# Spreading the input loads, output stores and matrix lookup over three DMA-issuing engines, with x cut one half per pair

A Trainium2 kernel in raw Bass, reviewed for correctness before it was run.

## The reference

~~~python
import numpy as np
import jax
import jax.numpy as jnp
def _softmax(x, axis=-1):
    return jax.nn.softmax(x, axis=axis)
def _gelu(x):
    return jax.nn.gelu(x, approximate=True)
def _silu(x):
    return jax.nn.silu(x)
def _sigmoid(x):
    return jax.nn.sigmoid(x)
def _layernorm(x, axis=-1, eps=1e-05):
    m = jnp.mean(x, axis=axis, keepdims=True)
    v = jnp.var(x, axis=axis, keepdims=True)
    return (x - m) / jnp.sqrt(v + eps)
def _scatter_add(tgt, idx, src, axis=0):
    return tgt.at[idx].add(src)
def _segment_sum(src, seg, n):
    return jax.ops.segment_sum(src, seg, n)
kernel_name = 'mk_cond_resid_d1_seqx_r2_a8e0ed'
def setup_inputs(seed: int=0):
    np.random.seed(seed)
    _w = jnp.asarray
    def _rec_inputs():
        import jax
        import jax.numpy as jnp
        _rk = jax.random.key(seed)
        x = -0.0001546 + 1 * jax.random.normal(jax.random.fold_in(_rk, 1), (8, 512, 512), jnp.float32)
        _lenS = 512 - jax.random.randint(jax.random.fold_in(_rk, 7), (8,), 0, max(1, 512 // 4) + 1, jnp.int32)
        _lenS2 = 512 - jax.random.randint(jax.random.fold_in(_rk, 8), (8,), 0, max(1, 512 // 4) + 1, jnp.int32)
        itok_B_1_98 = jax.random.randint(jax.random.fold_in(_rk, 11), (8,), 1, 99, jnp.int32)
        return (x, itok_B_1_98)
    x, itok_B_1_98 = _rec_inputs()
    def _L0_cond_setup():
        import jax, jax.numpy as jnp
        import numpy as np
        B = 128
        D = 512
        K = 100
        key = jax.random.key(seed)
        kx, kt, ks = jax.random.split(key, 3)
        x = jax.random.normal(kx, (B, D, D), dtype=jnp.float32)
        T = jax.random.normal(kt, (K, D, D), dtype=jnp.float32)
        fwd_steps = jax.random.randint(ks, (B,), 1, K + 1, dtype=jnp.int64)
        return {'x': x, 'fwd_steps': fwd_steps, 'T': T}
    _L0_cond_all = _L0_cond_setup()
    _L0_cond_in = {k: v for k, v in _L0_cond_all.items() if k in ('T',)}
    del _L0_cond_all
    return {'x': x, 'itok_B_1_98': itok_B_1_98, 'L0_cond_T': _L0_cond_in['T']}
def reference(x, itok_B_1_98, L0_cond_T):
    import jax
    import jax.numpy as jnp
    def _L0_cond_ref(x, fwd_steps, T):
        import jax, jax.numpy as jnp
        import numpy as np
        B = 128
        D = 512
        K = 100
        Tb = T[fwd_steps - 1]
        return jnp.einsum('bij,bjk->bik', Tb, x)
    x = x + _L0_cond_ref(x, itok_B_1_98, L0_cond_T)
    return x
_drawn_inputs = setup_inputs
def setup_inputs(seed=0):
    import zlib
    import numpy as np
    out = dict(_drawn_inputs(seed))
    spreads = {}
    factors = {}
    for name, (base, spread) in spreads.items():
        noise = np.random.default_rng([zlib.crc32(name.encode()), seed]).standard_normal(out[name].shape)
        drawn = base * np.exp(spread * noise) if base else spread * noise
        out[name] = jnp.asarray(drawn.astype(out[name].dtype))
    for name, factor in factors.items():
        out[name] = (out[name] * factor).astype(out[name].dtype)
    return out
~~~

## The kernel before

This version passed the check below.

~~~python
import concourse.bass as bass
from concourse import mybir
from contextlib import ExitStack
def cond_resid(nc, x, itok, T, out):
    fp32 = mybir.dt.float32
    fp32r = mybir.dt.float32r
    ALU = mybir.AluOpType
    COPY = mybir.ActivationFunctionType.Copy
    B, D, _ = x.shape
    K = T.shape[0]
    P = 128
    N = D // P
    Q = 32
    G = P // Q
    UNITS = B * N
    PAIRS = UNITS // 2
    X_SLOTS, T_SLOTS, X_SETS, T_SETS, OUT_SLOTS = 4, 2, 3, 4, 2
    RADIX = 4096.0
    LEAN = 1.0 - 0.5 / RADIX
    WARM = 6
    x_part = x.rearrange("b (g u c) k -> b g c u k", g=G, c=Q)
    out_part = out.rearrange("b (g u c) k -> b g c u k", g=G, c=Q)
    T_part = T.rearrange("t (m n q) (g c) -> t g q m n c", n=N, q=Q, g=G)
    itok_row = itok.rearrange("(a b) -> a b", a=1)
    ctx = ExitStack()
    with ctx:
        sb = lambda name, shape, dt: ctx.enter_context(nc.sbuf_tensor(name, shape, dt))
        ps = lambda name, shape: ctx.enter_context(nc.psum_tensor(name, shape, fp32))
        sem = lambda name: ctx.enter_context(nc.semaphore(name))
        x_sb = [sb(f"x_sb{s}", [P, N, D], fp32) for s in range(X_SLOTS)]
        first_T = sb("first_T", [P, G, P], fp32)
        T_sb = [sb(f"T_sb{s}", [P, G, N, P], fp32) for s in range(T_SLOTS)]
        xH = [sb(f"xH{s}", [P, N, D], fp32r) for s in range(X_SETS)]
        xL = [sb(f"xL{s}", [P, N, D], fp32r) for s in range(X_SETS)]
        xD = [sb(f"xD{s}", [P, N, D], fp32r) for s in range(X_SETS)]
        TH_r = [sb(f"TH_r{s}", [P, 2, N, P], fp32r) for s in range(T_SETS)]
        TL = [sb(f"TL{s}", [P, 2, N, P], fp32r) for s in range(T_SETS)]
        TD_r = [sb(f"TD_r{s}", [P, 2, N, P], fp32r) for s in range(T_SETS)]
        out_sb = [sb(f"out_sb{s}", [P, N, D], fp32) for s in range(OUT_SLOTS)]
        eye = sb("eye", [P, P], fp32)
        turned = ps("turned", [P, 2, N, P])
        xH_copy = ps("xH_copy", [P, 2, D])
        same = [ps(f"same{i}", [P, D]) for i in range(2)]
        diff = [ps(f"diff{i}", [P, D]) for i in range(2)]
        eye_step = sem("eye_step")
        x_loaded = [sem(f"x_loaded{s}") for s in range(X_SLOTS)]
        first_T_loaded = sem("first_T_loaded")
        T_loaded = [sem(f"T_loaded{s}") for s in range(T_SLOTS)]
        turned_ready = sem("turned_ready")
        TH_ready = sem("TH_ready")
        TL_ready = sem("TL_ready")
        TD_ready = sem("TD_ready")
        xH_ready = sem("xH_ready")
        xH_copied = sem("xH_copied")
        first_xL_ready = [sem(f"first_xL_ready{n}") for n in range(N)]
        xL_ready = sem("xL_ready")
        xD_ready = sem("xD_ready")
        same_ready = sem("same_ready")
        seeded = sem("seeded")
        diff_ready = sem("diff_ready")
        sum_ready = sem("sum_ready")
        stored = [sem(f"stored{s}") for s in range(OUT_SLOTS)]
        last_stored = sem("last_stored")
        block = ctx.enter_context(nc.Block())
        def T_pairs(k):
            return [p for p in ([1, 2] if k == 0 else [k + 2]) if p < PAIRS]
        def x_halves(k):
            return [h for h in ([2, 3] if k == 0 else [k + 3]) if h < 2 * B]
        def half(tiles, h):
            return tiles[h // 2 % X_SETS][:, 2 * (h % 2):2 * (h % 2) + 2]
        def load_x(eng, b, g):
            s = b % X_SLOTS
            eng.dma_start(x_sb[s][g * Q:(g + 1) * Q], x_part[b, g]).then_inc(x_loaded[s], 16)
        def store(eng, b, g, tiles, done):
            eng.dma_start(out_part[b, g, :, tiles], out_sb[b % OUT_SLOTS][g * Q:(g + 1) * Q, tiles]).then_inc(done, 16)
        @block.sync
        def _(sp):
            def matrix(b):
                t = sp.value_load(itok_row[0:1, bass.ds(b, 1)]) - 1
                t = t + (t < 0) * K
                t = t * (t > 0)
                t = t + (t > K - 1) * (K - 1 - t)
                return sp.snap(t, min_val=0, max_val=K - 1)
            def load_T(t, b, g):
                sp.dma_start(T_sb[b % T_SLOTS][g * Q:(g + 1) * Q],
                             T_part[bass.ds(t, 1), g].rearrange("a q m n c -> (a q) m n c")
                             ).then_inc(T_loaded[b % T_SLOTS], 16)
            t = matrix(0)
            for g in range(G):
                sp.dma_start(first_T[g * Q:(g + 1) * Q],
                             T_part[bass.ds(t, 1), g, :, :, 0].rearrange("a q m c -> (a q) m c")
                             ).then_inc(first_T_loaded, 16)
            for g in range(G):
                load_T(t, 0, g)
            for g in range(G):
                load_x(sp, 1, g)
            t = matrix(1)
            for g in range(G):
                load_T(t, 1, g)
            for b in range(2, X_SLOTS):
                for g in range(G):
                    load_x(sp, b, g)
            for b in range(B):
                if b + T_SLOTS < B:
                    t = matrix(b + T_SLOTS)
                    sp.wait_ge(turned_ready, (b + 1) * N)
                    for g in range(G):
                        load_T(t, b + T_SLOTS, g)
                if b < B - 1:
                    sp.wait_ge(sum_ready, (b + 1) * N)
                    for g in range(G):
                        store(sp, b, g, slice(0, N), stored[b % OUT_SLOTS])
                    if b + X_SLOTS < B:
                        for g in range(G):
                            load_x(sp, b + X_SLOTS, g)
            sp.wait_ge(sum_ready, UNITS - 1)
            for g in range(G):
                store(sp, B - 1, g, slice(0, N - 1), last_stored)
            sp.wait_ge(sum_ready, UNITS)
            for g in range(G // 2):
                store(sp, B - 1, g, slice(N - 1, N), last_stored)
            sp.wait_ge(last_stored, 16 * 2 * G)
            for s in range(OUT_SLOTS):
                sp.wait_ge(stored[s], 16 * G * ((B - 2 - s) // OUT_SLOTS + 1))
        @block.scalar
        def _(act):
            def cut_x(b, u):
                act.wait_ge(x_loaded[b % X_SLOTS], 16 * G)
                nc.scalar.activation(xH[0][:, u], x_sb[0][:, u], COPY, scale=LEAN).then_inc(xH_ready, 1)
            def cut_x_half(h):
                b = h // 2
                act.wait_ge(x_loaded[b % X_SLOTS], 16 * G * (b // X_SLOTS + 1))
                if b >= X_SETS:
                    act.wait_ge(same_ready, (b - X_SETS + 1) * N)
                i = 2 * (h % 2)
                nc.scalar.activation(half(xH, h), x_sb[b % X_SLOTS][:, i:i + 2], COPY, scale=LEAN).then_inc(xH_ready, 2)
            def copy_xH_half(h):
                act.wait_ge(xH_ready, 2 * h + 2)
                if h > 2:
                    act.wait_ge(xD_ready, 2 * h)
                nc.scalar.activation(xH_copy[:], half(xH, h).bitcast(fp32), COPY).then_inc(xH_copied, 2)
            def cut_T(U):
                act.wait_ge(turned_ready, U + 1)
                nc.scalar.activation(TH_r[U // 2][:, U % 2], turned[:, U % 2], COPY, scale=LEAN / RADIX).then_inc(TH_ready, 1)
            def cut_T_pair(p):
                act.wait_ge(turned_ready, 2 * p + 2)
                if p >= T_SETS:
                    act.wait_ge(same_ready, 2 * (p - T_SETS) + 2)
                    act.wait_ge(TD_ready, 2 * (p - T_SETS) + 2)
                nc.scalar.activation(TH_r[p % T_SETS][:], turned[:], COPY, scale=LEAN / RADIX).then_inc(TH_ready, 2)
            def seed(U):
                act.wait_ge(same_ready, U + 1)
                if U >= 2:
                    act.wait_ge(sum_ready, U - 1)
                nc.scalar.activation(diff[U % 2][:], same[U % 2][:], COPY, scale=-(RADIX + 1.0)).then_inc(seeded, 1)
            for g in range(G):
                load_x(act, 0, g)
            cut_x(0, 0)
            cut_x(0, 1)
            cut_T(0)
            cut_x(0, 2)
            cut_x(0, 3)
            cut_T(1)
            for k in range(PAIRS):
                seed(2 * k)
                for p in T_pairs(k)[:1]:
                    cut_T_pair(p)
                for h in x_halves(k)[:1]:
                    cut_x_half(h)
                seed(2 * k + 1)
                for h in x_halves(k)[:1]:
                    copy_xH_half(h)
                for p in T_pairs(k)[1:]:
                    cut_T_pair(p)
                for h in x_halves(k)[1:]:
                    cut_x_half(h)
                    copy_xH_half(h)
            act.wait_ge(sum_ready, UNITS)
            for g in range(G // 2, G):
                store(act, B - 1, g, slice(N - 1, N), last_stored)
        @block.gpsimd
        def _(pool):
            nc.gpsimd.memset(eye[:], 0.0).then_inc(eye_step, 1)
            pool.wait_ge(eye_step, 1)
            nc.gpsimd.affine_select(out=eye[:], in_=eye[:], compare_op=ALU.not_equal, fill=1.0,
                                    base=0, pattern=[[-1, P]], channel_multiplier=1).then_inc(eye_step, 1)
            def first_xL(u):
                pool.wait_ge(xH_ready, u + 1)
                nc.gpsimd.tensor_tensor(xL[0][:, u], x_sb[0][:, u], xH[0][:, u].bitcast(fp32), ALU.subtract
                                        ).then_inc(first_xL_ready[u], 1)
            def cut_x_half(h):
                b, i = h // 2, 2 * (h % 2)
                pool.wait_ge(xH_ready, 2 * h + 2)
                nc.gpsimd.tensor_tensor(half(xL, h), x_sb[b % X_SLOTS][:, i:i + 2], half(xH, h).bitcast(fp32),
                                        ALU.subtract).then_inc(xL_ready, 2)
            def cut_T(U):
                pool.wait_ge(TL_ready, U + 1)
                nc.gpsimd.tensor_tensor(TD_r[U // 2][:, U % 2], TH_r[U // 2][:, U % 2].bitcast(fp32),
                                        TL[U // 2][:, U % 2].bitcast(fp32), ALU.subtract).then_inc(TD_ready, 1)
            def cut_T_pair(p):
                s = p % T_SETS
                pool.wait_ge(TL_ready, 2 * p + 2)
                if p >= T_SETS:
                    pool.wait_ge(diff_ready, 2 * (p - T_SETS) + 2)
                nc.gpsimd.tensor_tensor(TD_r[s][:], TH_r[s][:].bitcast(fp32), TL[s][:].bitcast(fp32), ALU.subtract
                                        ).then_inc(TD_ready, 2)
            for u in (0, 2, 3):
                first_xL(u)
            cut_T(0)
            cut_T(1)
            for k in range(PAIRS):
                for h in x_halves(k)[:1]:
                    cut_x_half(h)
                for p in T_pairs(k)[:1]:
                    cut_T_pair(p)
                for h in x_halves(k)[1:]:
                    cut_x_half(h)
                for p in T_pairs(k)[1:]:
                    cut_T_pair(p)
        @block.vector
        def _(dve):
            def first_xL(u):
                dve.wait_ge(xH_ready, u + 1)
                nc.vector.tensor_tensor(xL[0][:, u], x_sb[0][:, u], xH[0][:, u].bitcast(fp32), ALU.subtract
                                        ).then_inc(first_xL_ready[u], 1)
            def first_xD(u):
                dve.wait_ge(first_xL_ready[u], 1)
                nc.vector.scalar_tensor_tensor(xD[0][:, u], xL[0][:, u].bitcast(fp32), -RADIX,
                                               xH[0][:, u].bitcast(fp32), ALU.mult, ALU.add).then_inc(xD_ready, 1)
            def cut_x_half(h):
                dve.wait_ge(xL_ready, 2 * h - N + 2)
                dve.wait_ge(xH_copied, 2 * h - N + 2)
                if h // 2 >= X_SETS:
                    dve.wait_ge(diff_ready, (h // 2 - X_SETS + 1) * N)
                nc.vector.scalar_tensor_tensor(half(xD, h), half(xL, h).bitcast(fp32), -RADIX, xH_copy[:],
                                               ALU.mult, ALU.add).then_inc(xD_ready, 2)
            def turn(U):
                b, n = U // N, U % N
                if U == 0:
                    dve.wait_ge(first_T_loaded, 16 * G)
                    rows = first_T[:]
                else:
                    dve.wait_ge(T_loaded[b % T_SLOTS], 16 * G * (b // T_SLOTS + 1))
                    rows = T_sb[b % T_SLOTS][:, :, n]
                if U >= 2:
                    dve.wait_ge(TL_ready, U - 1)
                nc.vector.transpose(turned[:, U % 2].rearrange("p u (m q) -> p m u q", q=Q),
                                    rows.rearrange("p m (u c) -> p m u c", c=Q)).then_inc(turned_ready, 1)
            def cut_T(U):
                dve.wait_ge(TH_ready, U + 1)
                nc.vector.scalar_tensor_tensor(TL[U // 2][:, U % 2], TH_r[U // 2][:, U % 2].bitcast(fp32), -RADIX,
                                               turned[:, U % 2], ALU.mult, ALU.add).then_inc(TL_ready, 1)
            def cut_T_pair(p):
                s = p % T_SETS
                dve.wait_ge(TH_ready, 2 * p + 2)
                nc.vector.scalar_tensor_tensor(TL[s][:], TH_r[s][:].bitcast(fp32), -RADIX, turned[:],
                                               ALU.mult, ALU.add).then_inc(TL_ready, 2)
            def sum_up(U):
                b, n = U // N, U % N
                dve.wait_ge(diff_ready, U + 1)
                if n == 0 and b >= OUT_SLOTS:
                    dve.wait_ge(stored[b % OUT_SLOTS], 16 * G * (b // OUT_SLOTS))
                nc.vector.tensor_tensor(out_sb[b % OUT_SLOTS][:, n], x_sb[b % X_SLOTS][:, n], diff[U % 2][:],
                                        ALU.subtract).then_inc(sum_ready, 1)
            turn(0)
            first_xL(1)
            cut_T(0)
            first_xD(1)
            first_xD(0)
            turn(1)
            cut_T(1)
            first_xD(2)
            first_xD(3)
            for k in range(PAIRS):
                for p in T_pairs(k)[:1]:
                    turn(2 * p)
                    turn(2 * p + 1)
                if k:
                    sum_up(2 * k - 1)
                for p in T_pairs(k)[:1]:
                    cut_T_pair(p)
                sum_up(2 * k)
                for h in x_halves(k)[:1]:
                    cut_x_half(h)
                for p in T_pairs(k)[1:]:
                    turn(2 * p)
                    turn(2 * p + 1)
                    cut_T_pair(p)
                for h in x_halves(k)[1:]:
                    cut_x_half(h)
            sum_up(UNITS - 1)
        @block.tensor
        def _(pe):
            def warm_up():
                for i in range(2):
                    for j in range(N):
                        nc.tensor.matmul(diff[i][:, j * P:(j + 1) * P], eye[:], eye[:], start=(j == 0), stop=(j == N - 1))
                for _ in range(WARM):
                    nc.tensor.matmul(same[1][:, 0:P], eye[:], eye[:], start=True, stop=True)
            def multiply_same(U):
                b, n = U // N, U % N
                p, i, s = U // 2 % T_SETS, U % 2, b % X_SETS
                if U >= 2:
                    pe.wait_ge(seeded, U - 1)
                pe.wait_ge(TH_ready, U + 1)
                for j in range(N):
                    if n == 0:
                        pe.wait_ge(xH_ready, b * N + j + 1)
                    nc.tensor.matmul(same[U % 2][:], TH_r[p][:, i, j], xH[s][:, j], start=(j == 0), stop=False)
                pe.wait_ge(TL_ready, U + 1)
                for j in range(N):
                    if n == 0 and b == 0:
                        pe.wait_ge(first_xL_ready[j], 1)
                    elif n == 0:
                        pe.wait_ge(xL_ready, (b - 1) * N + j + 1)
                    done = nc.tensor.matmul(same[U % 2][:], TL[p][:, i, j], xL[s][:, j], start=False, stop=(j == N - 1))
                done.then_inc(same_ready, 1)
            def multiply_diff(U):
                b, n = U // N, U % N
                p, i, s = U // 2 % T_SETS, U % 2, b % X_SETS
                pe.wait_ge(seeded, U + 1)
                pe.wait_ge(TD_ready, U + 1)
                for j in range(N):
                    if n == 0:
                        pe.wait_ge(xD_ready, max(2, b * N + j + 1))
                    done = nc.tensor.matmul(diff[U % 2][:], TD_r[p][:, i, j], xD[s][:, j], start=False,
                                            stop=(j == N - 1), skip_group_check=True)
                done.then_inc(diff_ready, 1)
            pe.wait_ge(eye_step, 2)
            warm_up()
            for U in range(UNITS):
                multiply_same(U)
                if U:
                    multiply_diff(U - 1)
            multiply_diff(UNITS - 1)
def kernel(x, itok_B_1_98, L0_cond_T):
    import numpy as np
    import concourse.bacc as bacc
    from concourse.bass_utils import run_bass_kernel_spmd
    nc = bacc.Bacc("TRN2", target_bir_lowering=False, num_devices=1)
    arrays, args = {}, []
    for name, a in (("x", x), ("itok", itok_B_1_98), ("T", L0_cond_T)):
        arrays[name] = np.ascontiguousarray(a)
        args.append(nc.dram_tensor(name, arrays[name].shape, mybir.dt.from_np(arrays[name].dtype),
                                   kind="ExternalInput").ap())
    out = nc.dram_tensor("out", arrays["x"].shape, mybir.dt.float32, kind="ExternalOutput").ap()
    cond_resid(nc, *args, out)
    return run_bass_kernel_spmd(nc, [arrays], core_ids=[0]).results[0]["out"]
~~~

## The change

The change shortens the start and evens out DMA issue. The first x tile arrives from the Activation and Pool queues, the first T matrix from SP and Activation, and later x loads move to Activation, two partition groups per pair. Stores are split between SP (groups 0 and 1) and Activation (groups 2 and 3). The x splitting now runs two halves ahead (`[k + 2]`) in every trip, so the first trip no longer does double work.

~~~diff
--- before.py
+++ after.py
@@ -44,8 +44,10 @@
         diff = [ps(f"diff{i}", [P, D]) for i in range(2)]
         eye_step = sem("eye_step")
         x_loaded = [sem(f"x_loaded{s}") for s in range(X_SLOTS)]
         first_T_loaded = sem("first_T_loaded")
+        first_x_loaded = sem("first_x_loaded")
+        first_x_by_pool = sem("first_x_by_pool")
         T_loaded = [sem(f"T_loaded{s}") for s in range(T_SLOTS)]
         turned_ready = sem("turned_ready")
         TH_ready = sem("TH_ready")
         TL_ready = sem("TL_ready")
@@ -64,73 +66,66 @@
         block = ctx.enter_context(nc.Block())
         def T_pairs(k):
             return [p for p in ([1, 2] if k == 0 else [k + 2]) if p < PAIRS]
         def x_halves(k):
-            return [h for h in ([2, 3] if k == 0 else [k + 3]) if h < 2 * B]
+            return [h for h in [k + 2] if h < 2 * B]
         def half(tiles, h):
             return tiles[h // 2 % X_SETS][:, 2 * (h % 2):2 * (h % 2) + 2]
-        def load_x(eng, b, g):
-            s = b % X_SLOTS
-            eng.dma_start(x_sb[s][g * Q:(g + 1) * Q], x_part[b, g]).then_inc(x_loaded[s], 16)
+        def load_x(eng, b, g, done):
+            eng.dma_start(x_sb[b % X_SLOTS][g * Q:(g + 1) * Q], x_part[b, g]).then_inc(done, 16)
+        def load_first_T(eng, t, g):
+            eng.dma_start(first_T[g * Q:(g + 1) * Q], T_part[bass.ds(t, 1), g, :, :, 0].rearrange("a q m c -> (a q) m c")
+                          ).then_inc(first_T_loaded, 16)
+        def load_T(eng, t, b, g):
+            eng.dma_start(T_sb[b % T_SLOTS][g * Q:(g + 1) * Q],
+                          T_part[bass.ds(t, 1), g].rearrange("a q m n c -> (a q) m n c")
+                          ).then_inc(T_loaded[b % T_SLOTS], 16)
         def store(eng, b, g, tiles, done):
             eng.dma_start(out_part[b, g, :, tiles], out_sb[b % OUT_SLOTS][g * Q:(g + 1) * Q, tiles]).then_inc(done, 16)
+        def matrix(eng, b):
+            t = eng.value_load(itok_row[0:1, bass.ds(b, 1)]) - 1
+            t = t + (t < 0) * K
+            t = t * (t > 0)
+            t = t + (t > K - 1) * (K - 1 - t)
+            return eng.snap(t, min_val=0, max_val=K - 1)
         @block.sync
         def _(sp):
-            def matrix(b):
-                t = sp.value_load(itok_row[0:1, bass.ds(b, 1)]) - 1
-                t = t + (t < 0) * K
-                t = t * (t > 0)
-                t = t + (t > K - 1) * (K - 1 - t)
-                return sp.snap(t, min_val=0, max_val=K - 1)
-            def load_T(t, b, g):
-                sp.dma_start(T_sb[b % T_SLOTS][g * Q:(g + 1) * Q],
-                             T_part[bass.ds(t, 1), g].rearrange("a q m n c -> (a q) m n c")
-                             ).then_inc(T_loaded[b % T_SLOTS], 16)
-            t = matrix(0)
+            t = matrix(sp, 0)
+            for g in (0, 1):
+                load_first_T(sp, t, g)
+            for g in (0, 1):
+                load_T(sp, t, 0, g)
+            t = matrix(sp, 1)
             for g in range(G):
-                sp.dma_start(first_T[g * Q:(g + 1) * Q],
-                             T_part[bass.ds(t, 1), g, :, :, 0].rearrange("a q m c -> (a q) m c")
-                             ).then_inc(first_T_loaded, 16)
-            for g in range(G):
-                load_T(t, 0, g)
-            for g in range(G):
-                load_x(sp, 1, g)
-            t = matrix(1)
-            for g in range(G):
-                load_T(t, 1, g)
-            for b in range(2, X_SLOTS):
-                for g in range(G):
-                    load_x(sp, b, g)
+                load_T(sp, t, 1, g)
             for b in range(B):
-                if b + T_SLOTS < B:
-                    t = matrix(b + T_SLOTS)
+                if b + 2 < B:
+                    t = matrix(sp, b + 2)
                     sp.wait_ge(turned_ready, (b + 1) * N)
                     for g in range(G):
-                        load_T(t, b + T_SLOTS, g)
+                        load_T(sp, t, b + 2, g)
                 if b < B - 1:
                     sp.wait_ge(sum_ready, (b + 1) * N)
-                    for g in range(G):
+                    for g in (0, 1):
                         store(sp, b, g, slice(0, N), stored[b % OUT_SLOTS])
-                    if b + X_SLOTS < B:
-                        for g in range(G):
-                            load_x(sp, b + X_SLOTS, g)
             sp.wait_ge(sum_ready, UNITS - 1)
-            for g in range(G):
+            for g in (0, 1):
                 store(sp, B - 1, g, slice(0, N - 1), last_stored)
             sp.wait_ge(sum_ready, UNITS)
-            for g in range(G // 2):
+            for g in (0, 1):
                 store(sp, B - 1, g, slice(N - 1, N), last_stored)
             sp.wait_ge(last_stored, 16 * 2 * G)
             for s in range(OUT_SLOTS):
                 sp.wait_ge(stored[s], 16 * G * ((B - 2 - s) // OUT_SLOTS + 1))
         @block.scalar
         def _(act):
             def cut_x(b, u):
-                act.wait_ge(x_loaded[b % X_SLOTS], 16 * G)
+                act.wait_ge(first_x_loaded, 32)
+                act.wait_ge(first_x_by_pool, 32)
                 nc.scalar.activation(xH[0][:, u], x_sb[0][:, u], COPY, scale=LEAN).then_inc(xH_ready, 1)
             def cut_x_half(h):
                 b = h // 2
-                act.wait_ge(x_loaded[b % X_SLOTS], 16 * G * (b // X_SLOTS + 1))
+                act.wait_ge(x_loaded[b % X_SLOTS], 16 * G * ((b - 1) // X_SLOTS + 1))
                 if b >= X_SETS:
                     act.wait_ge(same_ready, (b - X_SETS + 1) * N)
                 i = 2 * (h % 2)
                 nc.scalar.activation(half(xH, h), x_sb[b % X_SLOTS][:, i:i + 2], COPY, scale=LEAN).then_inc(xH_ready, 2)
@@ -152,35 +147,57 @@
                 act.wait_ge(same_ready, U + 1)
                 if U >= 2:
                     act.wait_ge(sum_ready, U - 1)
                 nc.scalar.activation(diff[U % 2][:], same[U % 2][:], COPY, scale=-(RADIX + 1.0)).then_inc(seeded, 1)
-            for g in range(G):
-                load_x(act, 0, g)
+            for g in (2, 3):
+                load_x(act, 0, g, first_x_loaded)
+            t = matrix(act, 0)
+            for g in (2, 3):
+                load_first_T(act, t, g)
+            for g in (2, 3):
+                load_T(act, t, 0, g)
             cut_x(0, 0)
             cut_x(0, 1)
+            cut_x(0, 2)
+            for g in (2, 3):
+                load_x(act, 1, g, x_loaded[1])
             cut_T(0)
-            cut_x(0, 2)
             cut_x(0, 3)
+            for g in (0, 1):
+                load_x(act, 1, g, x_loaded[1])
             cut_T(1)
             for k in range(PAIRS):
+                b = k // 2
                 seed(2 * k)
+                for h in x_halves(k):
+                    if k:
+                        cut_x_half(h)
+                if b + 2 < B:
+                    for g in ((2, 3) if k % 2 == 0 else (0, 1)):
+                        if b >= 2:
+                            act.wait_ge(sum_ready, (b - 1) * N)
+                        load_x(act, b + 2, g, x_loaded[(b + 2) % X_SLOTS])
                 for p in T_pairs(k)[:1]:
                     cut_T_pair(p)
-                for h in x_halves(k)[:1]:
-                    cut_x_half(h)
                 seed(2 * k + 1)
-                for h in x_halves(k)[:1]:
+                if k % 2 == 0 and b:
+                    act.wait_ge(sum_ready, b * N)
+                    for g in (2, 3):
+                        store(act, b - 1, g, slice(0, N), stored[(b - 1) % OUT_SLOTS])
+                for h in x_halves(k):
+                    if not k:
+                        cut_x_half(h)
                     copy_xH_half(h)
                 for p in T_pairs(k)[1:]:
                     cut_T_pair(p)
-                for h in x_halves(k)[1:]:
-                    cut_x_half(h)
-                    copy_xH_half(h)
-            act.wait_ge(sum_ready, UNITS)
-            for g in range(G // 2, G):
-                store(act, B - 1, g, slice(N - 1, N), last_stored)
+            for n in (N - 1, N):
+                act.wait_ge(sum_ready, (B - 1) * N + n)
+                for g in (2, 3):
+                    store(act, B - 1, g, slice(0, n) if n < N else slice(n - 1, n), last_stored)
         @block.gpsimd
         def _(pool):
+            for g in (0, 1):
+                load_x(pool, 0, g, first_x_by_pool)
             nc.gpsimd.memset(eye[:], 0.0).then_inc(eye_step, 1)
             pool.wait_ge(eye_step, 1)
             nc.gpsimd.affine_select(out=eye[:], in_=eye[:], compare_op=ALU.not_equal, fill=1.0,
                                     base=0, pattern=[[-1, P]], channel_multiplier=1).then_inc(eye_step, 1)
@@ -208,15 +225,13 @@
                 first_xL(u)
             cut_T(0)
             cut_T(1)
             for k in range(PAIRS):
-                for h in x_halves(k)[:1]:
+                for p in T_pairs(k)[:-1]:
+                    cut_T_pair(p)
+                for h in x_halves(k):
                     cut_x_half(h)
-                for p in T_pairs(k)[:1]:
-                    cut_T_pair(p)
-                for h in x_halves(k)[1:]:
-                    cut_x_half(h)
-                for p in T_pairs(k)[1:]:
+                for p in T_pairs(k)[-1:]:
                     cut_T_pair(p)
         @block.vector
         def _(dve):
             def first_xL(u):
@@ -279,16 +294,14 @@
                     sum_up(2 * k - 1)
                 for p in T_pairs(k)[:1]:
                     cut_T_pair(p)
                 sum_up(2 * k)
-                for h in x_halves(k)[:1]:
+                for h in x_halves(k):
                     cut_x_half(h)
                 for p in T_pairs(k)[1:]:
                     turn(2 * p)
                     turn(2 * p + 1)
                     cut_T_pair(p)
-                for h in x_halves(k)[1:]:
-                    cut_x_half(h)
             sum_up(UNITS - 1)
         @block.tensor
         def _(pe):
             def warm_up():
~~~

## The check

The check is the build for the chip, then a run in the instruction-level simulator with its race detector on. The run must end, and the outputs must be finite and agree with the reference within bounds. The ways it can end:

A. it passes
B. a data race: two accesses to the same memory (SBUF, PSUM or DRAM) that nothing orders, a PSUM bank conflict among them
C. a semaphore race: a wait that different increments can meet, or an increment or clear that is not ordered with a wait and can change what the wait sees
D. deadlock or hang: instructions wait on each other for ever, whether the build finds the cycle, the simulator stops, or the run times out
E. NaN or inf turns up in an output or on the way
F. wrong values: finite, but they differ from the reference by more than the check allows
G. a read of memory that was never written or still holds another tile's data, or an access out of bounds
H. the build refuses the kernel: no space, an operand or instruction that the hardware rules do not allow, or a check of the builder such as low-precision accumulation
I. the chip stops the program with an error

## The review, before the run

Sizes: B=8, N=4, UNITS=32, PAIRS=16, four x slots, three x sets, two T slots and two out slots.

**x loads.** Batch 0 gets groups 2 and 3 on `first_x_loaded` and groups 0 and 1 on `first_x_by_pool`, 32 each. `cut_x` waits for both, and the Pool and Vector readers follow through `xH_ready`.
- `x_loaded[0]` therefore first counts batch 4. The wait `16 * G * ((b - 1) // X_SLOTS + 1)` gives 64 for batches 1 to 4 and 128 for 5 to 7, matching the increments.
- Batch b+2 is loaded at k=2b and 2b+1, and first cut at k=2b+2.
- The waits and later loads of one semaphore share Activation's program order, so no later load can satisfy an early wait.

**x_sb reuse.** Loading b+2 overwrites batch b-2. `act.wait_ge(sum_ready, (b - 1) * N)` covers its last `sum_up`, and through PE the xH and xL reads. Batches 2 and 3 go to fresh slots.

**T loads.** `first_T_loaded` and `T_loaded[0]` each receive 32 from SP and 32 from Activation; `turn` waits for 64. Batch 2 goes into slot 0 only after `turned_ready` reaches 4, hence after `turn(1)` met its wait. The groups are disjoint partitions.

**Stores.** SP stores groups 0 and 1 of batches 0 to 6. Activation stores groups 2 and 3 of b-1 at even k for b=1 to 7, the same batches.
- `stored[s]` gains 64 per batch. `sum_up` waits for `16 * G * (b // OUT_SLOTS)`. The next batch on that semaphore cannot be stored until that wait has passed.
- The final waits are 256 and 192, for four and three batches.
- `last_stored` gets 4×16 from each engine, 128 in all. The slices (0,3) and (3,4) cover all tiles.

**x sets and xH_copy.** Halves 2 to 15 are each cut once, at k=0 to 13.
- `xH_ready` reaches 2h+2 after half h, while `xL_ready` and `xH_copied` reach 2h-2. Both agree with the waits.
- `copy_xH_half(h)` waits for `xD_ready` of 2h, so Vector has finished half h-1 before the PSUM copy is overwritten.
- Reuse of xH waits for `same_ready` of (b-2)*4. Pool's xL write has no wait of its own for old readers. It inherits this one, and the copy of h-1 has already waited for the xD reads of older halves.
- Reuse of xD waits for `diff_ready`.

**Deadlock.** For k=0, Activation does seed(0), T pair 1, seed(1), x half 2, its copy, then T pair 2.
- Vector does turns 2 and 3, T pair 1, sum 0, x half 2, turns 4 and 5, then T pair 2.
- Pool does T pair 1 before x half 2. That needs only `TL_ready` of 4, which Vector gives earlier. No cycle appears.
- For k≥1, same(2k) at a batch start needs halves k and k+1, cut at k-2 and k-1. Activation's store waits for `sum_ready` of 2k, which seed(2k+1) has already required.
- Vector's x half k+2 needs the copy made after seed(2k+1), whose wait on `sum_ready` asks only 2k. That comes from sum(2k-1), earlier in Vector's same trip.
- SP's T load for turns at even k needs `sum_ready` of 2k-4, long met.

**Space.** SBUF holds about 186.5 KiB per partition, inside the usable amount the Trainium skill ("SBUF — State Buffer") gives. PSUM is exactly eight banks, as before, with the same orderings on `turned`, `same` and `diff`.

**Operands.** The Pool DMA is plain fp32 to fp32. The Activation loads with a register index use a hardware-DGE engine, per the Trainium skill ("DMA: Bandwidth & Descriptors"). The index clamp is the same code, evaluated on each issuing engine.

**Numerics.** The split, scales and accumulation flags are untouched.

Least trusted is Activation's stream: it now mixes a register lookup, loads, stores and compute, and its increments share `stored` with SP. The counts above close it.

A 87%, B 3%, C 3%, D 3%, E 0.5%, F 1%, G 0.5%, H 1.5%, I 0.5%.
Forecast: A.

## The result

The version passed the check. It also gave the right result on a Trainium2 chip.

## An earlier try

An earlier version of this change deadlocked:

~~~text
DeadlockException: Deadlock detected!
simulate(): machine quiescent with 5 timeline(s) still parked — deadlock:
  core 0 I-1318: parked on SemWait { wait: SyncWait { sync_type: semaphore, id: 123, ant_name: Some("seeded"), wait_mode: sem_ge_imm, wait_value: Some(6), wait_reg: None }, receive_overhead_ns: 12 }
  core 0 I-139: parked on SemWait { wait: SyncWait { sync_type: semaphore, id: 125, ant_name: Some("sum_ready"), wait_mode: sem_ge_imm, wait_value: Some(4), wait_reg: None }, receive_overhead_ns: 0 }
  core 0 I-563: parked on SemWait { wait: SyncWait { sync_type: semaphore, id: 110, ant_name: Some("turned_ready"), wait_mode: sem_ge_imm, wait_value: Some(10), wait_reg: None }, receive_overhead_ns: 4 }
  core 0 I-852: parked on SemWait { wait: SyncWait { sync_type: semaphore, id: 112, ant_name: Some("TL_ready"), wait_mode: sem_ge_imm, wait_value: Some(10), wait_reg: None }, receive_overhead_ns: 8 }
  core 0 I-966: parked on SemWait { wait: SyncWait { sync_type: semaphore, id: 108, ant_name: Some("T_loaded0"), wait_mode: sem_ge_imm, wait_value: Some(128), wait_reg: None }, receive_overhead_ns: 11 }
  Core 0: SP waits for DVE, DVE waits for SP.
[cut]
~~~

From that version to this one:

~~~diff
--- before.py
+++ after.py
@@ -98,11 +98,11 @@
             for g in range(G):
                 load_T(sp, t, 1, g)
             for b in range(B):
-                if b >= 1 and b + 1 < B:
-                    t = matrix(sp, b + 1)
-                    sp.wait_ge(turned_ready, b * N)
+                if b + 2 < B:
+                    t = matrix(sp, b + 2)
+                    sp.wait_ge(turned_ready, (b + 1) * N)
                     for g in range(G):
-                        load_T(sp, t, b + 1, g)
+                        load_T(sp, t, b + 2, g)
                 if b < B - 1:
                     sp.wait_ge(sum_ready, (b + 1) * N)
                     for g in (0, 1):
~~~

## Why

The version holds because each engine's stream asks only for work that the other streams place earlier. The one ordering shown by a run to be critical is SP's T load against Vector's turns.

**T loads (decided by the earlier try).** Vector runs pairs 1 and 2 at k=0 and pair k+2 afterwards, so the first turn of batch 2, `turn(8)`, is in trip k=2. It waits for `16 * G * (b // T_SLOTS + 1)` = 128 on `T_loaded0`. In that same trip, after the turns, comes `sum_up(2 * k - 1)`, which is `sum_up(3)`. It raises `sum_ready` from 3 to 4.

- In the earlier try SP's trip 0 issued no T load and went straight to `sp.wait_ge(sum_ready, (b + 1) * N)`, a wait for 4. The load of batch 2 came next, in trip 1.
- SP therefore stood at `sum_ready` 4, before its load. Vector stood at `T_loaded0` 128, before `sum_up(3)`. SP waited for Vector's sum and Vector waited for SP's load.
- The other parked waits follow. Activation is at `turned_ready` 10 and Pool at `TL_ready` 10, both `cut_T_pair(4)`. PE is at `seeded` 6, in `multiply_diff(5)`, because `seed(5)` comes after Activation's parked cut.
- The earlier slot guard was sound: batch b+1 overwrites batch b-1, and `turned_ready` of b*N covers that. The load was only issued too late.

In the passing version trip b loads batch b+2 after `sp.wait_ge(turned_ready, (b + 1) * N)`. SP has then passed only `sum_ready` of 4b, given by `sum_up(4b-1)` in Vector's trip 2b. The first turns that need the load are in trip 2b+2. For b=0 no sum is needed, only `turn(3)`, in trip k=0.

**Trip k=0.** Vector runs `cut_x_half(2)`, which waits for `xH_copied` 2, before `turn(4)` and `turn(5)`. Activation runs `copy_xH_half(h)` before `for p in T_pairs(k)[1:]`, whose `cut_T_pair(2)` waits for `turned_ready` 6. With those two swapped on Activation, it would wait for turns that stand behind a Vector wait for its own later copy: a deadlock (not run).

**x_loaded counts.** Batch 0 now has its own semaphores, so `x_loaded[0]` first counts batch 4, to 64. The line `16 * G * ((b - 1) // X_SLOTS + 1)` asks 64 there. The old `b // X_SLOTS` would ask 128, which never comes, since there is no batch 8 (not run).

**Stores.** SP and Activation add 32 each per batch to `stored[s]`, 64 in all. Vector waits for `16 * G * (b // OUT_SLOTS)` before it writes the slot again. Activation's store of b-1 needs `sum_ready` of b*N = 2k. `seed(2k+1)` has already waited for exactly that, so the explicit wait repeats it. A store moved ahead of `seed(2k+1)` without its own wait would have only the 2k-1 that `seed(2k)` asks, leaving the last tile unordered (not run).

**x_sb reuse.** `act.wait_ge(sum_ready, (b - 1) * N)` precedes the load of b+2 and covers the last `sum_up` of b-2.

**Not settled.** The runs show one deadlock and one pass that differ in a few SP lines. They do not show which other waits are needed, how much slack remains, or whether the new distribution is faster. The deadlock report is printed only in part.

## On a chip

This version gave the right result on a Trainium2 chip, so for that run nothing is left open, but no repeat runs or timings are shown. The Trainium skill ("DMA: Bandwidth & Descriptors") says each engine finishes its part independently and only the full semaphore count means the data has landed. The code waits for the full sum of every group of loads before the next group on that semaphore is issued.

## The review in hindsight

The forecast was right. For the deadlock question the deciding step was "SP's T load for turns at even k needs `sum_ready` of 2k-4, long met." At k=2 that is zero. Against the earlier try the same count gives 2k, which is 4, while Vector has reached only 2k-1, which is 3, when it meets the turns. So the step used the right test and would have told the two versions apart.

The real weakness is one of emphasis. That step got one short line, without naming `turn(8)` or `sum_up(3)`. The review called Activation's stream the least trusted, while the cycle in the earlier try ran between SP and Vector. "No cycle appears" for k=0 listed the orders correctly but did not name the tight pair: Activation's copy of x half 2 must come before its cut of T pair 2.

## What to carry to other kernels

When loads move between trips or engines, check more than the slot-reuse wait. For each load, find the first instruction that needs it and list every wait the issuing engine must pass before it. If one of those waits is met only by work that the consuming engine places after that first need, the kernel deadlocks, as the earlier try did with a sound slot guard. When a first batch gets its own semaphores, recount every later threshold on the old ones.
